# A change to a kernel

A Trainium2 kernel in raw Bass. Each change is traced through the code before it is run; then its result is given, and at the end why.

## The inputs

From the reference program:

~~~python
kernel_name = 'mk_seq_postln_d1_jaxref_r4_95e708'
~~~

The reference program's inputs, by name, type and shape:

~~~text
L0_attn_x: float32 [8, 512, 256]
L0_attn_Wq: float32 [256, 256]
L0_attn_bq: float32 [256]
L0_attn_Wk: float32 [256, 256]
L0_attn_bk: float32 [256]
L0_attn_Wv: float32 [256, 256]
L0_attn_bv: float32 [256]
L0_attn_Wo: float32 [256, 256]
L0_attn_bo: float32 [256]
L0_attn_head_mask: float32 [16]
L0_ffn_wq: float32 [256, 256]
L0_ffn_wk: float32 [256, 256]
L0_ffn_wv: float32 [256, 256]
L0_ffn_wo: float32 [256, 256]
L0_ffn_w_router: float32 [256, 8]
L0_ffn_wg: float32 [8, 256, 704]
L0_ffn_wu: float32 [8, 256, 704]
L0_ffn_wd: float32 [8, 704, 256]
L0_ffn_g1: float32 [256]
L0_ffn_g2: float32 [256]
~~~

## The kernel

This version passes the check below. Parts that the changes do not touch are left out, as marked.

~~~python
from contextlib import ExitStack, contextmanager
import numpy as np
import concourse.bass as bass
from concourse import mybir
ALU = mybir.AluOpType
ACT = mybir.ActivationFunctionType
AX = mybir.AxisListType
F32 = mybir.dt.float32
F16 = mybir.dt.float16
BF16 = mybir.dt.bfloat16
I32 = mybir.dt.int32
ds = bass.ds
P = 128
B, S, D = 8, 512, 256
H, DH = 16, 16
T = B * S
QT = S // P
NT = T // P
KD = D // P
G, HG = 4, 4
E, F = 8, 704
# ... lines 22 to 26 left out
HI = SPARE // P
# ... lines 28 to 33 left out
def stage_semaphores(nc, prefix):
    handles = []
    def sem(name):
# ... lines 37 to 41 left out
def setup(nc, t, w_in, router_in, first_in, row_in, vec_in):
    with ExitStack() as ctx:
        sem = ctx.enter_context(stage_semaphores(nc, ""))
        w32 = ctx.enter_context(nc.sbuf_tensor("w32", [P, 8, KD, D], F32))
        r32 = ctx.enter_context(nc.sbuf_tensor("r32", [P, KD, E], F32))
        scale = ctx.enter_context(nc.sbuf_tensor("w_scale", [P, 8, KD], F32))
        bv_wide = ctx.enter_context(nc.sbuf_tensor("bv_wide", [P, 2, KD, P], F16))
        ps_bias = ctx.enter_context(nc.psum_tensor("ps_bias", [P, D], F32))
        loaded, filled, scaled, split_hi, split_lo = map(sem, (
            "setup_loaded", "setup_filled", "weight_scale_ready", "weights_hi", "weights_lo"))
        w_loaded = [sem(f"weight_loaded{j}") for j in range(9)]
        others_loaded, bias_mm = sem("others_loaded"), sem("bias_mm")
# ... lines 54 to 67 stand in the diff
                        sync.dma_start(dst, src, allow_slow_non_contiguous=True).then_inc(mask_loaded, 16)
# ... lines 69 to 77 stand in the diff
            pool.memset(t.mask_qk[:], 0.0).then_inc(filled, 1)
            pool.memset(t.mask_kq[:], 0.0).then_inc(filled, 1)
            pool.wait_ge(filled, 3)
            pool.affine_select(out=t.ident32[:], in_=t.ident32[:], pattern=[[-1, P]], compare_op=ALU.not_equal,
                               fill=1.0, base=0, channel_multiplier=1).then_inc(filled, 1)
            for i in range(HG):
                for x, along, down in ((t.mask_qk, -1, 1), (t.mask_kq, 1, -1)):
                    pool.affine_select(out=x[:, i], in_=x[:, i], pattern=[[along, P]], compare_op=ALU.is_ge,
                                       fill=NEG, base=0, channel_multiplier=down).then_inc(filled, 1)
            pool.wait_ge(filled, 12)
# ... lines 88 to 103 left out
        def _(vector):
# ... lines 105 to 114 left out
            vector.tensor_copy(scale[:, 3], t.head_mask[:]).then_inc(mask_scaled, 1)
            for k in range(KD):
                wide = t.bv[:, k:k + 1].broadcast_to([P, P])
                vector.tensor_copy(bv_wide[:, 0, k], wide).then_inc(bv_hi, 1)
                vector.wait_ge(bv_hi, k + 1)
                vector.tensor_tensor(bv_wide[:, 1, k], wide, bv_wide[:, 0, k], ALU.subtract).then_inc(bv_lo, 1)
            vector.wait_ge(mask_scaled, 1)
            for j in range(8):
# ... lines 123 to 134 stand in the diff
                                                    t.w_proj[:, j, 0, k], ALU.mult, ALU.subtract).then_inc(split_lo, 1)
            for k in range(KD):
                vector.wait_ge(split_hi, 8 * KD + k + 1)
                vector.tensor_tensor(t.w_router[:, 1, k], r32[:, k], t.w_router[:, 0, k],
                                     ALU.subtract).then_inc(split_lo, 1)
            vector.wait_ge(split_lo, 9 * KD)
# ... lines 141 to 148 stand in the diff
            for j in range(8):
                act.wait_ge(w_loaded[j], 16)
# ... lines 151 to 161 stand in the diff
                                       scale=scale[:, j, k:k + 1]).then_inc(split_hi, 1)
            act.wait_ge(w_loaded[8], 16)
            for k in range(KD):
                act.activation(t.w_router[:, 0, k], r32[:, k], ACT.Copy).then_inc(split_hi, 1)
            act.wait_ge(split_hi, 9 * KD)
def attention_tensors(nc, ctx, t):
    sb = lambda n, s, d: ctx.enter_context(nc.sbuf_tensor(n, s, d))
    t.ident_bf = sb("ident_bf", [P, P], BF16)
    t.mask_qk, t.mask_kq = sb("mask_qk", [P, HG, P], BF16), sb("mask_kq", [P, HG, P], BF16)
    t.cos, t.sin = sb("rope_cos", [P, S], F32), sb("rope_sin", [P, S], F32)
    t.w_proj = sb("w_proj", [P, 8, 2, KD, D], F16)
    t.w_router = sb("w_router_parts", [P, 2, KD, E], F16)
    t.bq, t.bk, t.g1 = sb("bq", [P, KD], F32), sb("bk", [P, KD], F32), sb("g1", [P, KD], F32)
    t.bv, t.head_mask = sb("bv", [P, KD], F32), sb("head_mask_rows", [P, KD], F32)
    t.bo, t.g2 = sb("bo", [P, D], F32), sb("g2", [P, 1, D], F32)
def attention_layers(nc, t, xT_dram, x_dram, x1_dram, matrices):
    NU = 2 * B
    NH, NG = 2 * NU, G * NU
    FIRST, LAST = -10, NG + 11
    unit = lambda u: 0 <= u < NU
    half = lambda h: 0 <= h < NH
    group = lambda n: 0 <= n < NG
    plain = lambda u: 0 <= u < B
    causal = lambda u: B <= u < NU
    width = lambda u, kt: S - kt * P if causal(u) else S
    at = lambda u, kt: 0 if kt % 2 == 0 else width(u, kt - 1)
    items = lambda n: 16 * min(n, NG // 2) + 12 * max(n - NG // 2, 0)
# ... lines 189 to 207 left out
    def filled_piece(engine, *piece):
        engine.wait_ge(piece_mm, numbers[piece] + 1)
    def emptied_piece(engine, *piece):
        engine.wait_ge(piece_out, numbers[piece] + 1)
    def weights_at(n):
        return [3 * (n // G) + n % G - 1] if group(n) and n % G > 0 else []
    with ExitStack() as ctx:
        sem = ctx.enter_context(stage_semaphores(nc, "a_"))
        several = lambda n, k: [sem(f"{n}{i}") for i in range(k)]
# ... lines 217 to 223 stand in the diff
        xT = sb("xT", [P, 2, 2, KD, S], F16)
# ... lines 225 to 237 stand in the diff
        aT = sb("aT", [P, 2, 2, KD, S], F16)
        x_res = sb("x_res", [P, 2, QT, D], F32)
        hid = sb("hid", [P, QT, D], F32)
        part = sb("part", [P, QT, 2, D], F16)
        squares = sb("squares", [P, QT, D], BF16)
        nT = sb("nT", [P, 2, KD, S], F16)
# ... lines 244 to 246 left out
        w_in, w_part = sb("w_in", [P, 2, WH], F32), sb("w_part", [P, 2, 2, WH], F16)
        ps_s, ps_m = ps("ps_s", [P, 3, S], F32), ps("ps_m", [P, 3, S], F32)
        ps_o, ps_x = ps("ps_o", [P, S], F32), ps("ps_x", [P, S], F32)
        ps_x16 = ps_x[:].bitcast(F16)
        x_loaded, xT_hi, xT_lo, piece_mm, piece_out = map(sem, (
            "x_loaded", "xT_hi", "xT_lo", "piece_mm", "piece_out"))
# ... lines 253 to 260 stand in the diff
            several(n, 2) for n in ("o_stored", "o_loaded", "den_loaded", "inv_stored", "inv_loaded"))
        res_loaded, x_stored = several("res_loaded", 2), several("x_stored", 2)
        biased, stat_out, aggregated, rstd_out, shift_out, ratio_out, rms_out, x1_out, part_hi, part_lo = map(sem, (
            "biased", "stat_out", "aggregated", "rstd_out", "shift_out", "ratio_out", "rms_out", "x1_out", "part_hi", "part_lo"))
        part_stored, squared, x_summed, n_out, filled, power_set = map(sem, (
            "part_stored", "squared", "x_summed", "n_out", "filled", "power_set"))
        w_loaded, w_stored = several("w_loaded", 2), several("w_stored", 2)
        w_hi, w_lo = sem("w_hi"), sem("w_lo")
# ... lines 269 to 279 left out
        def _(sync):
            def load_x(u):
                b = u % B
                if plain(u):
                    if u > 0:
                        sync.wait_ge(xT_lo, u)
                    src = xT_dram.rearrange("(k p) n -> p k n", p=P)[:, :, b * S:(b + 1) * S]
                    sync.dma_start(x_in[:], src).then_inc(x_loaded, 16)
                elif causal(u):
                    sync.wait_ge(part_stored, 16 * (b + 1))
                    if causal(u - 1):
                        filled_piece(sync, "turn", u - 1, 1)
                    sync.dma_start(x_parts[:], tiles(t.part_dram, b)).then_inc(x_loaded, 16)
            def swap(h):
                if half(h) and causal(h // 2):
                    k = h - NH // 2
# ... lines 296 to 308 stand in the diff
                if h == 0:
                    sync.wait_ge(filled, 1)
# ... lines 311 to 332 stand in the diff
                    sync.wait_ge(o_out, n + 1)
                    sync.dma_start(o_dram[n * P:(n + 1) * P], o32[:, n % 2]).then_inc(o_stored[n % 2], 16)
            def load_o(h):
                if half(h):
# ... lines 337 to 350 left out
            def load_inv(h):
                if half(h):
                    sync.wait_ge(inv_stored[h % 2], 16 * (h // 2 + 1))
                    if h >= 2:
                        sync.wait_ge(a_normed, h - 1)
                    src = inv_dram[h].rearrange("(k c) e -> k (c e)", c=16).rearrange("k (o s) -> k o s", o=1)
                    sync.dma_start(inv_half[:, h % 2], src.broadcast_to([8, DH, S])).then_inc(inv_loaded[h % 2], 16)
# ... lines 358 to 382 left out
            def load_weights(m):
                if 0 <= m < NW:
                    if m >= 2:
                        sync.wait_ge(w_lo, m - 1)
                    sync.dma_start(w_in[:, m % 2], matrix(matrices, m)).then_inc(w_loaded[m % 2], 16)
            def store_weights(m):
                if 0 <= m < NW:
                    sync.wait_ge(w_hi, m + 1)
                    sync.wait_ge(w_lo, m + 1)
                    for hl in range(2):
                        dst = matrix([w[hl] for w in t.w_dram], m)
                        sync.dma_start(dst, w_part[:, m % 2, hl]).then_inc(w_stored[m % 2], 16)
            load_weights(0)
            load_weights(1)
            for n in range(FIRST, LAST):
                u, g = n // G, n % G
                if n % 2 == 0:
# ... lines 400 to 402 left out
                        store_part(u - 3)
                        load_res(u - 1)
# ... lines 405 to 422 stand in the diff
                sync.wait_ge(w_stored[i], 16 * NW)
            sync.wait_ge(part_stored, 16 * NU)
        @block.gpsimd
        def _(pool):
            def split_x(u):
                if plain(u):
                    pool.wait_ge(x_loaded, 16 * (u + 1))
                    if u >= 2:
                        filled_piece(pool, "v", u - 2, 1)
                    pool.tensor_copy(xT[:, u % 2, 0], x_in[:]).then_inc(xT_hi, 1)
                    pool.wait_ge(xT_hi, u + 1)
                    pool.tensor_tensor(xT[:, u % 2, 1], x_in[:], xT[:, u % 2, 0], ALU.subtract).then_inc(xT_lo, 1)
            def turn_half(h):
                if half(h) and causal(h // 2):
                    k = h - NH // 2
                    pool.wait_ge(swapped, 32 * (k + 1))
                    for w in range(2):
                        op = pool.tensor_tensor(q_swap[:, w], q_swap[:, w], t.sin[:], ALU.mult)
                    op.then_inc(sin_out, 1)
            def split_high(h):
                if half(h):
                    if causal(h // 2):
                        pool.wait_ge(rope_out, 2 * (h - NH // 2) + 2)
                    else:
                        emptied_piece(pool, "qk", h // 2, 2 * (h % 2) + 1)
                    if h >= 2:
                        pool.wait_ge(qk_stored[h % 2], 16 * (h // 2))
                    pool.tensor_copy(qk[:, h % 2, :, 0], q32[:, h % 2]).then_inc(qk_hi, 1)
# ... lines 451 to 455 left out
            def normalise(h):
                if half(h):
                    u, c, s = h // 2, h % 2, h % 2
                    pool.wait_ge(o_loaded[s], 16 * (h // 2 + 1))
                    pool.wait_ge(inv_loaded[s], 16 * (h // 2 + 1))
                    pool.tensor_tensor(o_half[:, s], o_half[:, s], inv_half[:, s], ALU.mult).then_inc(a_normed, 1)
                    pool.wait_ge(a_normed, h + 1)
                    if u >= 2:
                        filled_piece(pool, "out", u - 2, 1)
                    pool.tensor_copy(aT[:, u % 2, 0, c], o_half[:, s]).then_inc(aT_hi, 1)
                    pool.wait_ge(aT_hi, h + 1)
                    pool.tensor_tensor(aT[:, u % 2, 1, c], o_half[:, s], aT[:, u % 2, 0, c],
                                       ALU.subtract).then_inc(aT_lo, 1)
            def bias(u):
                if plain(u):
                    pool.wait_ge(res_loaded[u % 2], 16 * (u // 2 + 1))
                    x = x_res[:, u % 2]
                    pool.tensor_tensor(x, x, t.bo[:].rearrange("p (o n) -> p o n", o=1).broadcast_to([P, QT, D]),
                                       ALU.add).then_inc(biased, 1)
# ... lines 475 to 505 left out
            def add_residual(u):
                if causal(u):
                    emptied_piece(pool, "out", u, 1)
                    pool.tensor_tensor(x_res[:, u % 2], hid[:], x_res[:, u % 2], ALU.add).then_inc(x_summed, 1)
# ... lines 510 to 524 left out
            for n in range(FIRST, LAST):
                u, g = n // G, n % G
                if n % 2 == 0:
# ... lines 528 to 533 left out
                        split_x(u + 2)
                    else:
# ... lines 536 to 550 stand in the diff
        def _(pe):
            place = [0]
            def piece_done(mm, *piece):
                assert numbers[piece] == place[0]
                place[0] += 1
                mm.then_inc(piece_mm, 1)
            def project(u, c):
# ... lines 558 to 565 left out
                for wh, xh in ((0, 0), (0, 1), (1, 0)):
                    for k in range(KD):
                        mm = pe.matmul(ps_x[:], t.w_proj[:, 4 * layer + w, wh, k, m * P:(m + 1) * P],
# ... lines 569 to 571 left out
            def project_v(u, i):
                layer = u // B
                for j in range(2):
                    n, q = 0, 2 * i + j
                    for wh, xh in ((0, 0), (1, 0), (0, 1)):
                        for k in range(KD):
                            mm = pe.matmul(ps_x[:, j * D:(j + 1) * D], xT[:, u % 2, xh, k, q * P:(q + 1) * P],
# ... lines 579 to 581 left out
            def turn_x(u, hl):
                pe.wait_ge(x_loaded, 16 * (u + 1))
                for k in range(KD):
                    for q in range(QT):
                        first = hl * D + k * P
                        mm = pe.transpose(ps_x16[:, k * S + q * P:k * S + (q + 1) * P],
                                          x_parts[:, q, first:first + P], t.ident16[:])
# ... lines 589 to 599 stand in the diff
                pe.wait_ge(aT_hi, 2 * u + 2)
                pe.wait_ge(aT_lo, 2 * u + 2)
                for j in range(2):
                    n, q = 0, 2 * i + j
                    for wh, ah in ((0, 0), (1, 0), (0, 1)):
                        for k in range(KD):
                            mm = pe.matmul(ps_x[:, j * D:(j + 1) * D], aT[:, u % 2, ah, k, q * P:(q + 1) * P],
# ... lines 607 to 609 left out
            def turn_parts(u, hl):
                pe.wait_ge(part_lo if hl else part_hi, u + 1)
                for k in range(KD):
                    for q in range(QT):
                        mm = pe.transpose(ps_x16[:, k * S + q * P:k * S + (q + 1) * P],
# ... lines 615 to 647 left out
            def where(n, j):
                o, i = j % 2, 2 * (n % 2) + j // 2
                first = o * P // 2
                return first, (n // 2) % 4, i
            def free_score(n, number):
                h = n // 2
                if number == items(n):
                    pe.wait_ge(rows_loaded[h % 4], 32 * (h // 4 + 1))
                if number >= 3:
                    pe.wait_ge(exp_out, number - 2)
# ... lines 658 to 670 stand in the diff
                                 kx[first:first + 48, r, pair, k0:k1], start=start, stop=stop)
            def score(n, quarter, i):
                u = n // G
# ... lines 674 to 678 left out
                number = items(n) + scores_before(u, quarter) + i
                bank = number % 3
                free_score(n, number)
                if kind == "whole":
                    mm = product(ps_s[:, bank], n, j, k, 0)
                elif kind == "first":
                    mm = product(ps_s[:, bank, 0:3 * P], n, j, 0, P)
                else:
                    w = S - (k + 1) * P
                    for a in range(2):
                        mm = product(ps_s[:, bank, a * w:(a + 1) * w], n, 2 * a + j, k, (k + 1) * P)
# ... lines 690 to 770 left out
        def _(act):
            def move_qk(u, c):
# ... lines 773 to 778 left out
                else:
                    bias = (t.bk if w else t.bq)[:, c // 2:c // 2 + 1]
                    act.activation(q32[:, h % 2, w], ps_x[:], ACT.Identity, bias=bias).then_inc(piece_out, 1)
            def move_v(u, i):
# ... lines 783 to 785 left out
                else:
                    act.wait_ge(filled, 2)
                act.activation(v_one[:, u % 2, 2 * i:2 * i + 2, :, 0:DH],
                               ps_x[:].rearrange("p (k h d) -> p k h d", k=2, d=DH), ACT.Copy).then_inc(piece_out, 1)
            def move_rows(u, c):
                h = 2 * u + c
# ... lines 792 to 798 stand in the diff
                act.activation(xT[:, u % 2, 0].rearrange("p k s -> p (k s)"), ps_x16[:], ACT.Copy).then_inc(piece_out, 1)
            def move_parts(u):
                filled_piece(act, "parts", u, 0)
                if causal(u - 1):
                    filled_piece(act, "logits", u - 1, 0)
                act.activation(nT[:, 0].rearrange("p k s -> p (k s)"), ps_x16[:], ACT.Copy).then_inc(piece_out, 1)
            def empty_piece(n, i):
                piece = piece_at(n, i)
                if piece is None:
                    return
                kind, u, k = piece
                if kind == "qk":
                    move_qk(u, k)
                elif kind == "v":
                    move_v(u, k)
                elif kind == "rows":
                    move_rows(u, k)
                elif kind == "turn" and k == 0:
                    move_x(u)
                elif kind == "parts" and k == 0:
                    move_parts(u)
# ... lines 820 to 859 left out
            def whiten(u, q):
                if plain(u):
                    if q == 0:
                        act.wait_ge(rstd_out, 2 * u + 2)
# ... lines 864 to 878 stand in the diff
                        act.wait_ge(rms_out, u + 1)
                        if u > 0:
                            act.wait_ge(part_stored, 16 * u)
                    act.wait_ge(x1_out, QT * u + q + 1)
                    op = act.activation(part[:, q, 0], x_res[:, u % 2, q], ACT.Copy, scale=rms[:, q:q + 1])
                    if q == QT - 1:
                        op.then_inc(part_hi, 1)
            def part_high_all(u):
                if causal(u):
                    act.wait_ge(n_out, QT * (u - B + 1))
                    if causal(u - 1):
                        filled_piece(act, "parts", u - 1, 1)
                    act.wait_ge(part_stored, 16 * u)
                    act.activation(part[:, :, 0], hid[:], ACT.Copy).then_inc(part_hi, 1)
# ... lines 893 to 904 stand in the diff
                        whiten(u - 2, quarter)
                    elif g == 2:
# ... lines 907 to 925 stand in the diff
                number = items(n) + 3 * quarter + i
                bank, s, o = number % 3, (n // 2) % 2, (1, 0, 0, 1)[quarter]
                pair = 2 * (n % 2)
# ... lines 929 to 932 left out
                elif i == 1:
                    q = 2 * (quarter // 2)
                    take(n, number, neg_max[:, s, q:q + 2, 1 - o, pair:pair + 2],
                         ps_m[:, bank].rearrange("p (q j k) -> p q j k", q=2, j=2))
                else:
                    pair += quarter // 2
                    take(n, number, neg_off[:, s, 3, o, pair:pair + 1], ps_m[:, bank, 0:3 * P])
# ... lines 940 to 952 stand in the diff
                    vector.reciprocal(den[:, h % 2], den[:, h % 2]).then_inc(inv_out, 1)
            def rope_cos(h, w):
                if half(h) and causal(h // 2):
                    emptied_piece(vector, "qk", h // 2, 2 * (h % 2) + w)
                    vector.tensor_tensor(q_cos[:, w], q32[:, h % 2, w], t.cos[:], ALU.mult).then_inc(cos_out, 1)
# ... lines 958 to 963 left out
            def move_x(u):
                if causal(u):
                    filled_piece(vector, "turn", u, 1)
                    filled_piece(vector, "v", u - 2, 1)
                    vector.tensor_copy(xT[:, u % 2, 1].rearrange("p k s -> p (k s)"), ps_x16[:]).then_inc(piece_out, 1)
            def move_parts(u):
                if causal(u):
                    filled_piece(vector, "parts", u, 1)
                    if causal(u - 1):
                        filled_piece(vector, "logits", u - 1, 0)
                    vector.tensor_copy(nT[:, 1].rearrange("p k s -> p (k s)"), ps_x16[:]).then_inc(piece_out, 1)
            def move_logits(u):
                if causal(u):
                    b = u - B
                    filled_piece(vector, "logits", u, 0)
                    vector.tensor_copy(t.logits[:, b * QT:(b + 1) * QT, :],
                                       ps_x[:, 0:QT * E].rearrange("p (q e) -> p q e", e=E)).then_inc(piece_out, 1)
            def residual(u, i):
                if not unit(u):
                    return
                filled_piece(vector, "out", u, i)
                x = x_res[:, u % 2, 2 * i:2 * i + 2]
                y = ps_x[:].rearrange("p (q n) -> p q n", q=2)
                if plain(u):
                    vector.wait_ge(biased, u + 1)
                    vector.tensor_tensor(x, y, x, ALU.add).then_inc(piece_out, 1)
                else:
                    vector.wait_ge(res_loaded[u % 2], 16 * (u // 2 + 1))
                    if u > B:
                        vector.wait_ge(part_lo, u)
                    vector.tensor_tensor(hid[:, 2 * i:2 * i + 2], y, x, ALU.add).then_inc(piece_out, 1)
# ... lines 995 to 1005 left out
            def scale_hidden(u, q):
                if causal(u):
# ... lines 1008 to 1010 left out
                    vector.scalar_tensor_tensor(hid[:, q], hid[:, q], rms[:, q:q + 1], t.g2[:, 0],
                                                ALU.mult, ALU.mult).then_inc(n_out, 1)
            def part_low(u, q):
                if plain(u):
                    if q == 0:
                        vector.wait_ge(part_hi, u + 1)
                    op = vector.scalar_tensor_tensor(part[:, q, 1], x_res[:, u % 2, q], rms[:, q:q + 1],
# ... lines 1018 to 1047 stand in the diff
                            aggregate(u - 1)
                    if n % 2 == 0:
                        if quarter < 2:
                            rope_cos((n + 6) // 2, quarter)
# ... lines 1052 to 1062 stand in the diff
        for ahead in range(n):
            if not isinstance(oldest, int) or 0 <= oldest + ahead < B:
                j = parity + ahead
                stages[n - 1 - ahead](oldest + ahead, j % 2, pair + j // 2)
# ... lines 1067 to 1080 left out
        for hl in range(2):
# ... lines 1082 to 1088 left out
        for hl in range(2):
# ... lines 1090 to 1093 left out
def route_tokens(nc, t):
    with ExitStack() as ctx:
        sem = ctx.enter_context(stage_semaphores(nc, "r_"))
        sb = lambda n, s, d: ctx.enter_context(nc.sbuf_tensor("r_" + n, s, d))
        ps = lambda n, s, d: ctx.enter_context(nc.psum_tensor("r_" + n, s, d))
# ... lines 1099 to 1112 left out
        before, row = sb("before", [P, E, NT], F32), sb("row", [P, NT, E], F32)
# ... lines 1114 to 1257 left out
def expert_tiles(nc, t):
    with ExitStack() as ctx:
        sem = ctx.enter_context(stage_semaphores(nc, "e_"))
        pair = lambda n: [sem(f"{n}{i}") for i in range(2)]
        sb = lambda n, s, d: ctx.enter_context(nc.sbuf_tensor("e_" + n, s, d))
        ps = lambda n, s, d: ctx.enter_context(nc.psum_tensor("e_" + n, s, d))
        w_up, w_down = t.w_up, t.w_down
        x = sb("x", [P, 2, 2, 2 * D], F16)
        take, put = sb("take", [P, 2, 2], I32), sb("put", [P, 2, 2], I32)
# ... lines 1267 to 1399 left out
            def move_x(r, s):
                act.wait_ge(xT_mm[s], r + 1)
                act.activation(xT[:, s], ps_xT[:], ACT.Copy).then_inc(xT_out[s], 1)
# ... lines 1403 to 1460 left out
def combine(nc, t, out):
    with ExitStack() as ctx:
        sem = ctx.enter_context(stage_semaphores(nc, "c_"))
        pair = lambda n: [sem(f"{n}{i}") for i in range(2)]
        sb = lambda n, s, d: ctx.enter_context(nc.sbuf_tensor("c_" + n, s, d))
        rows = sb("rows", [P, 2, 2, QT, D], F32)
# ... lines 1467 to 1471 left out
        loaded, stored = pair("loaded"), pair("stored")
        first, summed, stat_out, aggregated, power, mid_out, rstd_out, shift_out, done = map(sem, (
            "first", "summed", "stat_out", "aggregated", "power", "mid_out", "rstd_out", "shift_out", "done"))
# ... lines 1475 to 1530 left out
        def _(act):
            def normalise(b, s, k):
                act.wait_ge(rstd_out, b + 1)
                act.wait_ge(shift_out, b + 1)
                act.wait_ge(stored[s], k * 16)
                for q in range(QT):
                    act.activation(res[:, s, q], z[:, s, q], ACT.Identity, bias=small[:, s, 3, q:q + 1],
                                   scale=small[:, s, 1, q:q + 1]).then_inc(done, 1)
            pipeline(act, idle, normalise)
def feed_forward_kernel(nc, a, out):
    with ExitStack() as top:
        dram = lambda n, s, d: nc.dram_tensor(n, s, d).ap()
        sb = lambda n, s, d: top.enter_context(nc.sbuf_tensor(n, s, d))
# ... lines 1544 to 1549 left out
        t.ident32, t.ident16 = sb("ident32", [P, P], F32), sb("ident16", [P, P], F16)
        t.logits, t.weight = sb("logits", [P, NT, E], F32), sb("weight", [P, 2, NT], F32)
        t.token_of_row, t.slot_of_row = sb("token_of_row", [P, HI], I32), sb("slot_of_row", [P, HI], I32)
        t.tile_expert = sb("tile_expert", [P, MT], I32)
# ... lines 1554 to 1568 stand in the diff
            t.up_loaded, t.down_loaded = [sem(f"up_loaded{hl}") for hl in range(2)], sem("down_loaded")
            t.w_up = ctx.enter_context(nc.sbuf_tensor("w_up", [P, E, 2, KD, 2 * F], F16))
            t.w_down = ctx.enter_context(nc.sbuf_tensor("w_down", [P, E, 2, FT, D], F16))
# ... lines 1572 to 1603 left out
~~~

## The check

Each version is built for the chip and then run in the instruction-level simulator with its race detector on. The run must end, and the outputs must be finite and agree with the reference within bounds. A version can fail by a data race, a semaphore race, a deadlock, NaN or inf, wrong values, a read of memory that it has not written, or a refusal by the build. The simulator fills memory that was never written with NaN and refuses most reads of bytes that still belong to an earlier tile.

## Change 1, to the kernel above

~~~diff
--- before.py
+++ after.py
@@ -54,14 +54,14 @@
         bv_hi, bv_lo, bias_out = sem("bv_hi"), sem("bv_lo"), sem("bias_out")
         block = ctx.enter_context(nc.Block())
         mask_loaded, mask_scaled = sem("mask_loaded"), sem("mask_scaled")
-        def by_dim(x):
-            return x.rearrange("p (d h) -> p d h", d=DH)
-        def by_head(x):
-            return x.rearrange("p (h d) -> p d h", d=DH)
+        def by_dim(x, o):
+            return x[:, o * P // 2:(o + 1) * P // 2].rearrange("p (d i) -> p d i", i=4)
+        def by_head(x, o):
+            return x.rearrange("p (i o d) -> p o d i", o=2, d=DH)[:, o]
         @block.sync
         def _(sync):
             for dst, src in first_in:
-                sync.dma_start(dst, src).then_inc(loaded, 16)
+                sync.dma_start(dst, src, allow_slow_non_contiguous=True).then_inc(loaded, 16)
             for j, w in enumerate(w_in):
                 if j == 3:
                     for dst, src in row_in:
@@ -69,9 +69,9 @@
                 sync.dma_start(w32[:, j], w.rearrange("(k p) n -> p k n", p=P)).then_inc(w_loaded[j], 16)
             sync.dma_start(r32[:], router_in.rearrange("(k p) n -> p k n", p=P)).then_inc(w_loaded[8], 16)
             for dst, src in vec_in:
-                sync.dma_start(dst, src).then_inc(others_loaded, 16)
+                sync.dma_start(dst, src, allow_slow_non_contiguous=True).then_inc(others_loaded, 16)
             sync.wait_ge(others_loaded, 16 * len(vec_in))
-            sync.wait_ge(bias_out, 2)
+            sync.wait_ge(bias_out, 3)
         @block.gpsimd
         def _(pool):
             pool.memset(t.ident32[:], 0.0).then_inc(filled, 1)
@@ -123,12 +123,12 @@
                 for k in range(KD):
                     n = j * KD + k + 1
                     vector.wait_ge(split_hi, n)
-                    if j in (4, 5):
-                        for c in range(KD):
+                    if j in (0, 1, 4, 5):
+                        for c, o in ((0, 0), (0, 1), (1, 0), (1, 1)):
                             part = slice(c * P, (c + 1) * P)
                             low = vector.scalar_tensor_tensor(
-                                by_dim(t.w_proj[:, j, 1, k, part]), by_head(w32[:, j, k, part]), scale[:, j, k:k + 1],
-                                by_dim(t.w_proj[:, j, 0, k, part]), ALU.mult, ALU.subtract)
+                                by_dim(t.w_proj[:, j, 1, k, part], o), by_head(w32[:, j, k, part], o),
+                                scale[:, j, k:k + 1], by_dim(t.w_proj[:, j, 0, k, part], o), ALU.mult, ALU.subtract)
                         low.then_inc(split_lo, 1)
                     else:
                         vector.scalar_tensor_tensor(t.w_proj[:, j, 1, k], w32[:, j, k], scale[:, j, k:k + 1],
@@ -141,8 +141,9 @@
             vector.wait_ge(bias_mm, 1)
             vector.wait_ge(others_loaded, 16 * len(vec_in))
             vector.tensor_tensor(t.bo[:], ps_bias[:], t.bo[:], ALU.add).then_inc(bias_out, 1)
-            half = slice(0, P // 2)
-            vector.tensor_scalar(t.sin[half], t.sin[half], -1.0, None, ALU.mult).then_inc(bias_out, 1)
+            for first in (0, P // 2):
+                low_dims = slice(first, first + P // 4)
+                vector.tensor_scalar(t.sin[low_dims], t.sin[low_dims], -1.0, None, ALU.mult).then_inc(bias_out, 1)
         @block.scalar
         def _(act):
             act.wait_ge(scaled, 6)
@@ -151,11 +152,11 @@
                 if j == 3:
                     act.wait_ge(mask_scaled, 1)
                 for k in range(KD):
-                    if j in (4, 5):
-                        for c in range(KD):
+                    if j in (0, 1, 4, 5):
+                        for c, o in ((0, 0), (0, 1), (1, 0), (1, 1)):
                             part = slice(c * P, (c + 1) * P)
-                            high = act.activation(by_dim(t.w_proj[:, j, 0, k, part]), by_head(w32[:, j, k, part]),
-                                                  ACT.Copy, scale=scale[:, j, k:k + 1])
+                            high = act.activation(by_dim(t.w_proj[:, j, 0, k, part], o),
+                                                  by_head(w32[:, j, k, part], o), ACT.Copy, scale=scale[:, j, k:k + 1])
                         high.then_inc(split_hi, 1)
                     else:
                         act.activation(t.w_proj[:, j, 0, k], w32[:, j, k], ACT.Copy,
@@ -217,7 +218,7 @@
         sb = lambda n, s, d: ctx.enter_context(nc.sbuf_tensor("a_" + n, s, d))
         ps = lambda n, s, d: ctx.enter_context(nc.psum_tensor("a_" + n, s, d))
         dram = lambda n, s, d: nc.dram_tensor("a_" + n, s, d).ap()
-        qk_dram = dram("qk_dram", [NH, P, 2, 2, S], F16)
+        qk_dram = dram("qk_dram", [NH, 4, P, S], F16)
         o_dram, inv_dram = dram("o_dram", [NG * P, S], F32), dram("inv_dram", [NH, P, 32], F32)
         x_in = sb("x_in", [P, KD, S], F32)
         x_parts = sb("x_parts", [P, QT, 2 * D], F16)
@@ -225,13 +226,14 @@
         q32 = sb("q32", [P, 2, 2, S], F32)
         q_swap, q_cos = sb("q_swap", [P, 2, S], F32), sb("q_cos", [P, 2, S], F32)
         qk = sb("qk", [P, 2, 2, 2, S], F16)
-        qx, kx = sb("qx", [P, 4, 4, S], F16), sb("kx", [P, 4, 4, S], F16)
+        qkx = sb("qkx", [P, 2, 4, 4, S], F16)
+        qx, kx = qkx[:, 0], qkx[:, 1]
         v_one = sb("v_one", [P, 2, QT, H, 32], F32)
         probs = sb("probs", [P, 2, HG, 2 * S], F32)
         neg_max = sb("neg_max", [P, 2, QT, 2, 4], F32)
         neg_off = sb("neg_off", [P, 2, QT, 2, 4], F32)
-        max_parts = sb("max_parts", [P, 2, QT, 2, 2, 4], F16)
-        rows = sb("rows", [16, 2, S], F16)
+        shift_max = sb("shift_max", [P, 2, QT, 2, 4], F16)
+        rows = sb("rows", [8, 2, S], F16)
         o32 = sb("o32", [P, 2, S], F32)
         o_half, inv_half = sb("o_half", [P, 2, S], F32), sb("inv_half", [P, 2, S], F32)
         den = sb("den", [P, 2, 32], F32)
@@ -253,8 +255,8 @@
         swapped, cos_out, sin_out, rope_out, qk_hi, qk_lo = map(sem, (
             "swapped", "cos_out", "sin_out", "rope_out", "qk_hi", "qk_lo"))
         qk_stored, qk_loaded, rows_loaded = several("qk_stored", 2), several("qk_loaded", 4), several("rows_loaded", 4)
-        scores_mm, exp_out, max_mm, max_out, max_joined, max_hi, max_lo = map(sem, (
-            "scores_mm", "exp_out", "max_mm", "max_out", "max_joined", "max_hi", "max_lo"))
+        scores_mm, exp_out, max_mm, max_out, max_joined = map(sem, (
+            "scores_mm", "exp_out", "max_mm", "max_out", "max_joined"))
         pv_mm, o_out, inv_out, a_normed, aT_hi, aT_lo = map(sem, (
             "pv_mm", "o_out", "inv_out", "a_normed", "aT_hi", "aT_lo"))
         o_stored, o_loaded, den_loaded, inv_stored, inv_loaded = (
@@ -296,13 +298,14 @@
                     emptied_piece(sync, "qk", h // 2, 2 * (h % 2) + 1)
                     if k > 0:
                         sync.wait_ge(rope_out, 2 * k)
-                    m = P // 2
-                    for d, s in ((0, m), (m, 0)):
-                        sync.dma_start(q_swap[d:d + m], q32[s:s + m, h % 2]).then_inc(swapped, 16)
+                    dims = lambda x, e: x.rearrange("(o e x) w s -> e o x (w s)", o=2, e=2)[e]
+                    for e in range(2):
+                        sync.dma_start(dims(q_swap[:], e), dims(q32[:, h % 2], 1 - e)).then_inc(swapped, 16)
             def store_qk(h):
                 if half(h):
                     sync.wait_ge(qk_lo, h + 1)
-                    sync.dma_start(qk_dram[h], qk[:, h % 2]).then_inc(qk_stored[h % 2], 16)
+                    sync.dma_start(qk_dram[h].rearrange("f p s -> p f s"),
+                                   qk[:, h % 2].rearrange("p w l s -> p (w l) s")).then_inc(qk_stored[h % 2], 16)
             def load_qk(h):
                 if not half(h):
                     return
@@ -311,22 +314,18 @@
                 sync.wait_ge(qk_stored[h % 2], 16 * (h // 2 + 1))
                 if h >= 4:
                     sync.wait_ge(scores_mm, items(2 * (h - 4) + 2))
-                for w, x, terms in ((0, qx, (0, 0, 1)), (1, kx, (0, 1, 0))):
-                    for n, hl in enumerate(terms):
-                        for o in range(2):
-                            src = qk_dram[h][:, w, hl]
-                            if causal(h // 2):
-                                src = src.rearrange("(d i o) s -> o d i s", i=4, o=2)[o]
-                            else:
-                                src = src.rearrange("(i o d) s -> o d i s", i=4, o=2)[o]
-                            first = o * P // 2 + n * DH
-                            sync.dma_start(x[first:first + DH, h % 4], src).then_inc(qk_loaded[h % 4], 16)
+                for o in range(2):
+                    src = qk_dram[h].rearrange("f (o d i) s -> o d f (i s)", o=2, i=4)[o]
+                    for n, (q_part, k_part) in enumerate(((0, 3), (0, 2), (1, 2))):
+                        first = o * P // 2 + n * DH
+                        sync.dma_start(qkx[first:first + DH, :, h % 4].rearrange("p w i s -> p w (i s)"),
+                                       src[:, q_part:k_part + 1:k_part - q_part]).then_inc(qk_loaded[h % 4], 16)
             def load_rows(h):
                 if half(h):
                     emptied_piece(sync, "rows", h // 2, h % 2)
                     for o in range(2):
                         first = o * P // 2 + 3 * DH
-                        sync.dma_start(qx[first:first + 2, h % 4], rows[8 * o:8 * o + 8, h % 2]
+                        sync.dma_start(qkx[first:first + 1, 0, h % 4], rows[4 * o:4 * o + 4, h % 2]
                                        ).then_inc(rows_loaded[h % 4], 16)
             def store_o(n):
                 if group(n):
@@ -405,18 +404,20 @@
                     else:
                         load_x(u + 3)
                     store_o(n - 1)
+                    for m in weights_at(n - 1):
+                        store_weights(m)
+                        load_weights(m + 2)
                     load_o(n // 2 - 1)
                 else:
+                    load_rows((n + 1) // 2)
                     store_inv((n - 3) // 2)
-                    load_inv((n - 3) // 2)
-                    load_rows((n + 1) // 2)
+                    store_o(n - 1)
                     if g == 3:
                         store_x(u - 2)
-                    store_o(n - 1)
-                for m in weights_at(n - 1):
-                    store_weights(m)
-                    load_weights(m + 2)
-                if n % 2 == 1:
+                    load_inv((n - 3) // 2)
+                    for m in weights_at(n - 1):
+                        store_weights(m)
+                        load_weights(m + 2)
                     store_qk((n + 5) // 2)
             for i in range(2):
                 sync.wait_ge(x_stored[i], 16 * NU // 2)
@@ -536,15 +537,15 @@
                         part_low(u - 2)
                     turn_half(h)
                 else:
-                    if g == 1:
-                        bias(u - 1)
-                    else:
-                        add_residual(u - 1)
-                    normalise((n - 3) // 2)
                     h = (n + 5) // 2
                     if causal(h // 2):
                         split_high(h)
                         split_low(h)
+                    if g == 1:
+                        bias(u - 1)
+                    normalise((n - 3) // 2)
+                    if g == 3:
+                        add_residual(u - 1)
                 for m in weights_at(n):
                     split_weights(m)
         @block.tensor
@@ -589,11 +590,13 @@
                 piece_done(mm, "turn", u, hl)
             def turn_maxima(u, c):
                 h = 2 * u + c
-                pe.wait_ge(max_hi, h + 1)
-                pe.wait_ge(max_lo, h + 1)
+                if causal(u):
+                    pe.wait_ge(max_joined, h - NH // 2 + 1)
+                else:
+                    pe.wait_ge(max_out, items(2 * h + 2))
                 for q in range(QT):
-                    mm = pe.transpose(ps_x16[0:16, q * P:(q + 1) * P],
-                                      max_parts[:, h % 2, q].rearrange("p o l i -> p (o l i)"), t.ident16[:])
+                    mm = pe.transpose(ps_x16[0:8, q * P:(q + 1) * P],
+                                      shift_max[:, h % 2, q].rearrange("p o i -> p (o i)"), t.ident16[:])
                 piece_done(mm, "rows", u, c)
             def project_out(u, i):
                 layer = u // B
@@ -658,13 +661,13 @@
             def free_maximum(n, number):
                 h = n // 2
                 if number == items(n):
-                    pe.wait_ge(qk_loaded[h % 4], 192 * (h // 4 + 1))
+                    pe.wait_ge(qk_loaded[h % 4], 96 * (h // 4 + 1))
                 if number >= 3:
                     pe.wait_ge(max_out, number - 2)
             def product(out, n, j, kt, q0, start=True, stop=True, q1=S):
                 first, r, pair = where(n, j)
-                return pe.matmul(out, kx[first:first + 50, r, pair, kt * P:(kt + 1) * P],
-                                 qx[first:first + 50, r, pair, q0:q1], start=start, stop=stop)
+                return pe.matmul(out, kx[first:first + 49, r, pair, kt * P:(kt + 1) * P],
+                                 qx[first:first + 49, r, pair, q0:q1], start=start, stop=stop)
             def dot(out, n, j, q, k0, k1, start=True, stop=True):
                 first, r, pair = where(n, j)
                 return pe.matmul(out, qx[first:first + 48, r, pair, q * P:(q + 1) * P],
@@ -792,7 +795,7 @@
                 filled_piece(act, "rows", u, c)
                 if h >= 2:
                     act.wait_ge(rows_loaded[(h - 2) % 4], 32 * ((h - 2) // 4 + 1))
-                act.activation(rows[:, h % 2], ps_x16[0:16, 0:S], ACT.Copy).then_inc(piece_out, 1)
+                act.activation(rows[:, h % 2], ps_x16[0:8, 0:S], ACT.Copy).then_inc(piece_out, 1)
             def move_x(u):
                 filled_piece(act, "turn", u, 0)
                 filled_piece(act, "v", u - 2, 1)
@@ -864,15 +867,6 @@
                         act.wait_ge(shift_out, 2 * u + 2)
                     x = x_res[:, u % 2, q]
                     act.activation(x, x, ACT.Identity, bias=shift[:, q:q + 1], scale=rstd[:, q:q + 1]).then_inc(x1_out, 1)
-            def maxima_high(h):
-                if half(h):
-                    if causal(h // 2):
-                        act.wait_ge(max_joined, h - NH // 2 + 1)
-                    else:
-                        act.wait_ge(max_out, items(2 * h + 2))
-                    if h >= 2:
-                        filled_piece(act, "rows", (h - 2) // 2, h % 2)
-                    act.activation(max_parts[:, h % 2, :, :, 0], neg_max[:, h % 2], ACT.Copy).then_inc(max_hi, 1)
             def part_high(u, q):
                 if plain(u):
                     if q == 0:
@@ -893,12 +887,14 @@
             for n in range(FIRST, LAST):
                 u, g = n // G, n % G
                 for quarter in range(4):
+                    early = (1 if quarter < 2 else 0) if causal(u) else 3
                     for i in range(4):
                         if group(n) and i < len(score_items(u, quarter)):
                             exponential(n, quarter, i)
                         if quarter == 2 and i == 0:
                             empty_o(n - 1)
-                    empty_piece(n, quarter)
+                        if i == early:
+                            empty_piece(n, quarter)
                     if g == 3:
                         square(u - 1, quarter)
                     elif g == 1:
@@ -907,19 +903,22 @@
                         part_high(u - 2, quarter)
                         if quarter == 0:
                             part_high_all(u - 2)
-                    if n % 2 == 0 and quarter == 3:
-                        maxima_high((n + 2) // 2)
         @block.vector
         def _(vector):
             def take(n, number, out, src):
                 vector.wait_ge(max_mm, number + 1)
                 vector.tensor_reduce(out, src, AX.X, ALU.max, negate=True).then_inc(max_out, 1)
+            def rows_turned(h):
+                if half(h):
+                    filled_piece(vector, "rows", h // 2, h % 2)
             def row_max(n, quarter, i):
                 if group(n) and plain(n // G):
                     number = items(n) + 4 * quarter + i
                     j = (1, 0, 3, 2)[i]
                     pair = 2 * (n % 2) + j // 2
-                    take(n, number, neg_max[:, (n // 2) % 2, quarter, j % 2, pair:pair + 1], ps_m[:, number % 3])
+                    if n % 2 == 0 and quarter == 0 and i == 0:
+                        rows_turned(n // 2 - 2)
+                    take(n, number, shift_max[:, (n // 2) % 2, quarter, j % 2, pair:pair + 1], ps_m[:, number % 3])
             def causal_row_max(n, quarter, i):
                 if not (group(n) and causal(n // G)):
                     return
@@ -940,13 +939,9 @@
             def join_maxima(h):
                 if half(h) and causal(h // 2):
                     vector.wait_ge(max_out, items(2 * h + 2))
-                    vector.tensor_tensor(neg_max[:, h % 2], neg_max[:, h % 2], neg_off[:, h % 2],
+                    rows_turned(h - 2)
+                    vector.tensor_tensor(shift_max[:, h % 2], neg_max[:, h % 2], neg_off[:, h % 2],
                                          ALU.min).then_inc(max_joined, 1)
-            def maxima_low(h):
-                if half(h):
-                    vector.wait_ge(max_hi, h + 1)
-                    vector.tensor_tensor(max_parts[:, h % 2, :, :, 1], neg_max[:, h % 2], max_parts[:, h % 2, :, :, 0],
-                                         ALU.subtract).then_inc(max_lo, 1)
             def invert(h):
                 if half(h):
                     vector.wait_ge(den_loaded[h % 2], 16 * (h // 2 + 1))
@@ -1018,30 +1013,33 @@
                                                      part[:, q, 0], ALU.mult, ALU.subtract)
                     if q == QT - 1:
                         op.then_inc(part_lo, 1)
-            vector.memset(kx[:], 1.0).then_inc(filled, 1)
+            def empty_piece(n, quarter):
+                u, g = n // G, n % G
+                if g == 0 and quarter == 1:
+                    move_x(u + 2)
+                elif g == 1 and quarter == 0:
+                    move_parts(u - 3)
+                elif g == 2 and quarter == 0:
+                    move_logits(u - 3)
+                elif g == 2 and quarter >= 2:
+                    residual(u - 1, quarter - 2)
+            vector.memset(kx, 1.0).then_inc(filled, 1)
             vector.memset(v_one[:], 1.0).then_inc(filled, 1)
             vector.memset(neg_off[:], -NEG).then_inc(filled, 1)
             vector.wait_ge(filled, 3)
             for n in range(FIRST, LAST):
                 u, g = n // G, n % G
                 for quarter in range(4):
+                    early = causal((n + 3) // G)
                     for i in range(4):
                         row_max(n + 3, quarter, i)
                         if i < 3:
                             causal_row_max(n + 3, quarter, i)
-                    if g == 0:
-                        if quarter == 1:
-                            move_x(u + 2)
-                    elif g == 1:
-                        if quarter == 0:
-                            move_parts(u - 3)
+                        if i == (0 if early else 3):
+                            empty_piece(n, quarter)
+                    if g == 1:
                         scale_hidden(u - 2, quarter)
-                    elif g == 2:
-                        if quarter == 0:
-                            move_logits(u - 3)
-                        elif quarter >= 2:
-                            residual(u - 1, quarter - 2)
-                    else:
+                    elif g == 3:
                         part_low(u - 2, quarter)
                         statistics(u - 1, quarter)
                         if quarter == 3:
@@ -1052,11 +1050,10 @@
                         elif quarter == 3:
                             join_maxima((n + 2) // 2)
                     else:
-                        if quarter == 0:
-                            maxima_low((n + 1) // 2)
-                            invert((n - 3) // 2)
                         if quarter < 2:
                             rope_sum((n + 5) // 2, quarter)
+                        if quarter == 1:
+                            invert((n - 3) // 2)
 def pipeline(engine, *stages):
     n = len(stages)
     def step(oldest, pair, parity):
@@ -1554,15 +1551,17 @@
         with ExitStack() as ctx:
             attention_tensors(nc, ctx, t)
             row = lambda x: x.rearrange("(o n) -> o n", o=1).broadcast_to([P, x.shape[0]])
+            head_columns = lambda dst, src: [
+                (dst[o * P // 2:(o + 1) * P // 2], src.rearrange("(i o d) k -> o d i k", o=2, d=DH)[o]) for o in range(2)]
             setup(nc, t, [a["A_W" + k] for k in "qkvo"] + [a["F_w" + k] for k in "qkvo"], a["w_router"],
-                  [(t.bq[:], a["bq"]), (t.g1[:], a["g1"])],
+                  [(t.g1[:], a["g1"]), *head_columns(t.bq, a["bq"])],
                   [(t.bv[:], a["bv"].rearrange("(k p) -> p k", p=P)),
                    *[(t.head_mask[h * DH:(h + 1) * DH],
                       a["head_mask"].rearrange("(k h o) -> h o k", h=P // DH, o=1)[h].broadcast_to([DH, KD]))
                      for h in range(P // DH)]],
-                  [(t.bk[:], a["bk"]), (t.g2[:, 0], row(a["g2"])), (t.bo[:], row(a["bo"])),
-                   *[(x[:], a[n][0:DH].rearrange("e (o s) -> e o s", o=1).broadcast_to([DH, P // DH, S]))
-                     for x, n in ((t.cos, "cos"), (t.sin, "sin"))]])
+                  [*head_columns(t.bk, a["bk"]), (t.g2[:, 0], row(a["g2"])), (t.bo[:], row(a["bo"])),
+                   *[(x[first:first + P // 2], a[n][0:DH].rearrange("e (o s) -> e o s", o=1).broadcast_to([DH, 4, S]))
+                     for x, n in ((t.cos, "cos"), (t.sin, "sin")) for first in (0, P // 2)]])
             attention_layers(nc, t, a["xT"], a["x"], x1_dram, (a["wg"], a["wu"], a["wd"]))
         with ExitStack() as ctx:
             sem = ctx.enter_context(stage_semaphores(nc, "w_"))
~~~

### Trace

1. The diff, hunk by hunk.
 - Setup helpers: `by_dim`/`by_head` take `o`; in-chunk columns become o·64 + d·4 + i. Two DMA loops gain a flag. `bias_out` target goes 2→3.
 - Weight splits: j in (0, 1, 4, 5), four pieces each, on Vector and Scalar. The `t.sin` sign flip is done twice on 32 rows.
 - Tensors: `qk_dram` [NH,4,P,S]; `qkx` holds `qx`, `kx`; `shift_max` F16 replaces `max_parts`; `rows` has 8 partitions; `max_hi`, `max_lo` go.
 - Sync: `swap`, `store_qk`, `load_qk`, `load_rows` rewritten; loop order changed. Pool: `split_high` moves ahead of `normalise`, `add_residual` behind it.
 - PE: `turn_maxima` waits, 96 per `qk_loaded`, 49-row product. Scalar: `maxima_high` gone, earlier `empty_piece`. Vector: F16 maxima, `rows_turned`, earlier pieces, later `invert`.
 - Inputs: `head_columns` for biases, cos and sin in two halves.

2. Column layout. `by_head(x, o)` reads head 2i+o, dim d; `by_dim(x, o)` writes o·64 + 4d + i. Both are [P,16,4]. `where` gives o = j%2 and first = 64o, so q, k and their biases agree. `head_columns` puts source row (i,o,d) at o·64 + 4d + i, with 64·2 elements on each side. The cos rows are [16,4,S] into 64 partitions from 0 and 64, the same order. The negated rows for d<8 are 0..31 and 64..95. The increments are 1+1+1 = 3, matching `sync.wait_ge(bias_out, 3)`. `others_loaded` uses `len(vec_in)`, now 8. The wait on `loaded` is left out; no printed constant contradicts three DMAs.

3. Split ordering. Does one increment after four activations cover all? `high.then_inc(split_hi, 1)` sits on the last of four, and the Trainium skill's TensorE page gives the Scalar queue as strict FIFO. The low part waits for n = j·KD + k + 1, so the counts are unchanged. Closed.

4. `store_qk`/`load_qk`. Plane f = 2w + l gives q-hi 0, q-lo 1, k-hi 2, k-lo 3. The slices 0:4:3, 0:3:2 and 1:3:1 yield (0,3), (0,2), (1,2). The row groups multiply q-hi·k-lo, q-hi·k-hi, q-lo·k-hi: the former three terms in another order. Destination [16,2,4S] equals source [16,2,4S]. Six DMAs add 96, and PE waits 96·(h//4+1). Half 0 gives 96, half 4 gives 192, half 28 gives 768.

5. Who writes row first+48? In kx, `vector.memset(kx, 1.0)` does, and the loads touch rows 0..47 of each half only. In qx, `load_rows` writes one partition of 4·S elements from `rows[4 * o:4 * o + 4]`. Row 4o+i of the transpose is `shift_max[.., o, i]`. `free_score` waits `rows_loaded` 32, that is two DMAs. `dot` still reads 48 rows, so row 48 is not read early. A rounded F16 shift is the same for numerator and denominator of a row, so the softmax keeps its value.

6. `shift_max` reuse. Two slots are overwritten by half h while PE may read h-2. Plain: `rows_turned(n // 2 - 2)` stands before the first take of each half. Causal: `join_maxima` calls `rows_turned(h - 2)`. Readers wait `max_out` items(2h+2), or `max_joined` h-15. At h=16 the latter is 1. At h=17 the join waits for rows of 15, a plain half. Covered.
 The new output dtype is F16 for `tensor_reduce` with max. A maximum accumulates no rounding; the Trainium skill does not say that a builder refuses it.

7. Does the earlier emptying deadlock? PE runs three scores ahead of `exp_out`. In a causal early quarter Scalar has done i=0 and 1 before the piece, so PE may issue through i=4, past all four. Later quarters have done i=0, so PE reaches i=3. Vector, with three maxima per causal quarter, has taken i=0 and PE may issue all three. Plain keeps i=3. PE's own piece positions are left out, but the end of the quarter remains reachable.

8. Queue reorders. Sync at n=39 runs `load_rows(20)`, `store_inv(18)`, `store_o(38)`, `store_x(7)`, `load_inv(18)`. These wait for Scalar to empty rows 20 and o of 38 in step 39, and for Vector to invert 18 in quarter 1. Pool at 39 does `split_high(22)`, which needs `rope_sum` in quarters 0 and 1, then `normalise(18)`, then `add_residual(8)`.
 Would Scalar or Vector of step 39 need that `add_residual`? It reads `hid`; the printed in-place overwrite is `scale_hidden(u - 2)` at g=1, step 41 for unit 8. The body of `square` is left out, and the norm is of `hid`, which the "out" pieces already complete. `bias(u - 1)` at g=1 precedes `residual` at g=2. No printed cycle.

9. `swap`. `dims` splits partitions as "(o e x)" and takes [o, x, (w s)] = [2,32,1024]. For e=0 the destination is rows 0..31 and 64..95, and the source is rows 32..63 and 96..127. That is the right exchange of dims under the new order. Two DMAs add 32, as `turn_half` awaits.
 The second dimension steps single partitions while dim 0 steps 64. The Trainium skill's DMA page warns that such an SBUF-side pattern builds and runs, but on the chip the partition comes from dim 0 alone and the data lands in other bytes. Read so, `q_swap` would be mostly unwritten or wrong. With flat indexing, partition times row plus element, it addresses exactly the intended rows. The check judges by simulator, and no printed line settles which reading it uses. This stays open as the one real danger.

10. `normalise`, `invert`, `store_weights`: the moved waits name the same values. `store_weights` at step n waits for Pool's `split_weights` of step n-1, which needs only Sync work already issued. SBUF shrinks: `rows` and `shift_max` are smaller, and `qkx` equals the two old tensors.

11. Weighing. Layout, counts, write-after-read guards and queue order close on printed lines. The riskiest access is the [2,32,1024] view in `swap`: flat indexing in the simulator makes it right, dim-0-only addressing would give wrong values or unwritten reads. The F16 maximum output is a smaller build risk. The forecast leans to a pass, since the pattern is said to build and its flat meaning is exactly what the sine term needs, with `wait_ge(swapped, 32 * (k + 1))` ordering it.

Verdict before the run: it passes the check (chance of passing: 66 in 100).

### Result

The version was refused by the build.

~~~text
AssertionError: Cannot rearrange SBTensorHandle or PSumTensorHandle across different partitions
  line 281, in attention_layers: @block.sync
  line 399, in _: swap((n + 6) // 2)
  line 303, in swap: sync.dma_start(dims(q_swap[:], e), dims(q32[:, h % 2], 1 - e)).then_inc(swapped, 16)
  line 301, in <lambda>: dims = lambda x, e: x.rearrange("(o e x) w s -> e o x (w s)", o=2, e=2)[e]
~~~

## Trying a fix

The build refuses the rearrange inside `dims`, at the first call of `swap`. Its pattern `"(o e x) w s -> e o x (w s)"` splits the 128 partitions of `q_swap` and `q32` into o, e and x and reorders them, which the build does not permit for an `SBTensorHandle` or `PSumTensorHandle`. Step 9 of the trace saw that the second dimension steps partitions, but took the pattern as one that builds. The new layout o·64 + 4d + i set this off: with `P // 2` blocks the former slices sufficed, while exchanging d with d ± 8 now pairs rows 0..31 with 32..63 and 64..95 with 96..127. The repair can supply that exchange with contiguous partition slices: four DMAs of 32 rows. Their increments total 64 per half, so `turn_half` must wait for 64. Other printed partition splits are on DRAM tensors.

~~~diff
--- before.py
+++ after.py
@@ -299,7 +299,7 @@
                     if k > 0:
                         sync.wait_ge(rope_out, 2 * k)
-                    dims = lambda x, e: x.rearrange("(o e x) w s -> e o x (w s)", o=2, e=2)[e]
-                    for e in range(2):
-                        sync.dma_start(dims(q_swap[:], e), dims(q32[:, h % 2], 1 - e)).then_inc(swapped, 16)
+                    m = P // 4
+                    for d, s in ((0, m), (m, 0), (2 * m, 3 * m), (3 * m, 2 * m)):
+                        sync.dma_start(q_swap[d:d + m], q32[s:s + m, h % 2]).then_inc(swapped, 16)
             def store_qk(h):
                 if half(h):
@@ -437,5 +437,5 @@
                 if half(h) and causal(h // 2):
                     k = h - NH // 2
-                    pool.wait_ge(swapped, 32 * (k + 1))
+                    pool.wait_ge(swapped, 64 * (k + 1))
                     for w in range(2):
                         op = pool.tensor_tensor(q_swap[:, w], q_swap[:, w], t.sin[:], ALU.mult)
~~~

Each DMA now names one contiguous block of 32 partitions on both sides, so no partition is rearranged, and the four blocks cover all 128 rows. The wait of 64·(k + 1) counts every increment of the half, up to 1024 at k = 15. The new risk is a left-out wait on `swapped` with the old count. The refusal came early in the attention stage, so a later build fault or a race from the reordered queues may still show. Chance of passing: 77 in 100.

The patched version passed the check.

The run confirms that the slices build and that the check accepts the exchange with the wait of 64·(k + 1); the patched version was not run on a chip. The cause's "at the first call of `swap`" is false: earlier calls skip the body, and `dims` is first reached for h = 16, at n = 26. The patch cures the fault for the check, keeping the new layout and giving up the two-DMA form of the swap.

## Why change 1 failed

The rule comes from the message: the builder does not rearrange an `SBTensorHandle` or `PSumTensorHandle` across different partitions. Before the change, `q_swap[d:d + m]` and `q32[s:s + m, h % 2]` took contiguous partition slices and left that axis whole. The DMA page of the Trainium skill says that an SBUF-side view of this kind "Builds and runs but mis-addresses"; here the builder refuses the form before that could arise.

On a chip. The build refuses this version, so no program exists and nothing reaches a chip.

The trace in hindsight. Step 9 found the place but not the outcome. It worked out [2,32,1024], saw that the second dimension steps partitions, and cited the DMA page's warning. It then asked only whether the simulator reads the pattern flat or by dim 0, and step 11 relied on "the pattern is said to build". The operand's legality for the builder was left unasked.

The printed code offered a contrast. Where the change needs partition subsets of SBUF elsewhere it slices first, as in `qkx[first:first + DH, :, h % 4].rearrange("p w i s -> p w (i s)")`, and leaves `p` whole. The patterns `f (o d i) s` and `(i o d) k` split axes of DRAM sources, `qk_dram[h]` and `src`. Among the printed lines `dims` alone splits the partition axis of an SBUF tensor. That made a refusal a risk to weigh beside the DMA page's warning.

The counts in step 4 (96, 192, 768) and the 32 of step 9 recount correctly for the failing version. The F16 maximum output, named as a smaller build risk in step 11, also stands in the patched version, which passed. Step 10 counts `rows` as saving SBUF, but going from 16 to 8 partitions leaves its bytes per partition unchanged; the saving there comes from `shift_max` alone.

To carry over. When a change replaces partition slices of an SBUF tensor by a `rearrange`, check that the partition axis stays whole; splitting and reordering it was refused here, while slices such as `q_swap[d:d + m]` passed.
